# A change to a kernel

A Trainium2 kernel in Tile for eight cores. Each change is traced through the code before it is run; then its result is given, and at the end why.

## The inputs

From the reference program:

~~~python
kernel_name = 'mk_adj_resnorm_d2_adj_256_4a4ca0'
~~~

The reference program's inputs, by name, type and shape, before any split over the cores:

~~~text
x: bfloat16 [64, 256, 256]
adj: bfloat16 [64, 256, 256]
L0_gnn_W: bfloat16 [256, 256]
L0_gnn_b: bfloat16 [256]
L0_gnn_alpha: bfloat16 [1]
L1_gnn_w_se: bfloat16 [3, 256]
L1_gnn_b_se: bfloat16 [3]
L1_gnn_conv1_w: bfloat16 [256, 256, 1]
L1_gnn_bn1_g: bfloat16 [256]
L1_gnn_bn1_b: bfloat16 [256]
L1_gnn_bn1_m: bfloat16 [256]
L1_gnn_bn1_v: bfloat16 [256]
L1_gnn_conv2_w: bfloat16 [256, 256, 17]
L1_gnn_bn2_g: bfloat16 [256]
L1_gnn_bn2_b: bfloat16 [256]
L1_gnn_bn2_m: bfloat16 [256]
L1_gnn_bn2_v: bfloat16 [256]
L1_gnn_w_msg: bfloat16 [256, 256]
L1_gnn_b_msg: bfloat16 [256]
L1_gnn_w_ih: bfloat16 [768, 512]
L1_gnn_b_ih: bfloat16 [768]
L1_gnn_w_hh: bfloat16 [768, 256]
L1_gnn_b_hh: bfloat16 [768]
~~~

## The kernel

This version passes the check below.

~~~python
from concourse import mybir
import concourse.bass as bass
from concourse.masks import make_identity
BF = mybir.dt.bfloat16
F32 = mybir.dt.float32
ALU = mybir.AluOpType
ACT = mybir.ActivationFunctionType
AX = mybir.AxisListType
def input_shard_spec():
    ax = ("core_a", "core_b", "hbm")
    return {"x": (ax, None, None), "adj": (ax, None, None)}
def kernel(tc, ins, outs):
    nc = tc.nc
    V, S, G, T = nc.vector, nc.scalar, nc.gpsimd, nc.tensor
    out = outs[0]
    NB = 8
    from contextlib import ExitStack
    with ExitStack() as es:
        cp = es.enter_context(tc.tile_pool(name="const", bufs=1))
        bp = es.enter_context(tc.tile_pool(name="big", bufs=1))
        op = es.enter_context(tc.tile_pool(name="over", bufs=1))
        wp = es.enter_context(tc.tile_pool(name="wqp", bufs=1))
        sh = es.enter_context(tc.tile_pool(name="shared", bufs=1))
        wk = es.enter_context(tc.tile_pool(name="work", bufs=2))
        sp = es.enter_context(tc.tile_pool(name="small", bufs=3))
        ps = es.enter_context(tc.tile_pool(name="ps", bufs=4, space=bass.MemoryType.PSUM))
        pc = es.enter_context(tc.tile_pool(name="pc", bufs=2, space=bass.MemoryType.PSUM))
        pst = es.enter_context(tc.tile_pool(name="pst", bufs=2, space=bass.MemoryType.PSUM))
        def pbank(shape):
            return ps.tile(shape, F32, name="pb", tag="pb")
        def cbank(shape):
            return pc.tile(shape, F32, name="pc", tag="pc")
        def pbt(shape):
            return pst.tile(shape, BF, name="pt", tag="pt")
        x_sb = op.tile([128, 16, 256], BF, name="x_sb", offset=0)
        adj_sb = op.tile([128, 16, 256], BF, name="adj_sb", offset=8192)
        def load_pair(g):
            for eng, dst, src in ((nc.sync, adj_sb, ins["adj"]), (nc.scalar, x_sb, ins["x"])):
                eng.dma_start(
                    out=dst[:, 4 * g : 4 * g + 4, :].rearrange("p (b t) m -> p b (t m)", t=2),
                    in_=src[2 * g : 2 * g + 2].rearrange("b (p t) m -> p b (t m)", t=2),
                )
        load_pair(0)
        W_raw = sh.tile([128, 2, 256], BF, name="W_raw", offset=0)
        w1_raw = sh.tile([128, 2, 256], BF, name="w1_raw", offset=1024)
        wm_raw = sh.tile([128, 2, 256], BF, name="wm_raw", offset=2048)
        whh_raw = sh.tile([128, 6, 256], BF, name="whh_raw", offset=3072)
        wih_raw = sh.tile([128, 6, 512], BF, name="wih_raw", offset=6144)
        w2_raw = sh.tile([128, 2, 256, 17], BF, name="w2_raw", offset=12288)
        al_b = cp.tile([128, 1], BF, name="al_b")
        nc.sync.dma_start(out=al_b[:], in_=ins["L0_gnn_alpha"][:].partition_broadcast(128))
        nc.sync.dma_start(out=W_raw[:], in_=ins["L0_gnn_W"].rearrange("(c p) f -> p c f", p=128))
        b_bc = cp.tile([128, 256], BF, name="b_bc")
        nc.scalar.dma_start(out=b_bc[:], in_=ins["L0_gnn_b"][:].partition_broadcast(128))
        load_pair(1)
        load_pair(2)
        nc.sync.dma_start(out=wm_raw[:], in_=ins["L1_gnn_w_msg"].rearrange("(c p) f -> p c f", p=128))
        nc.sync.dma_start(out=w1_raw[:], in_=ins["L1_gnn_conv1_w"].rearrange("(c p) f o -> p c (f o)", p=128))
        ident = cp.tile([128, 128], BF, name="ident")
        make_identity(nc, ident[:])
        ones_r = cp.tile([1, 128], BF, name="ones_r")
        V.memset(ones_r[:], 1.0)
        ones_c = cp.tile([128, 1], BF, name="ones_c")
        V.memset(ones_c[:], 1.0)
        mhalf = cp.tile([128, 4], F32, name="mhalf")
        V.memset(mhalf[:], -0.5)
        vrow = cp.tile([32, 128], BF, name="vrow")
        V.memset(vrow[:], 0.0)
        w2v = ins["L1_gnn_conv2_w"].rearrange("(c p) f k -> p c f k", p=128)
        nc.sync.dma_start(
            out=adj_sb[:, 12:16, :].rearrange("p (b t) m -> p b (t m)", t=2),
            in_=ins["adj"][6:8].rearrange("b (p t) m -> p b (t m)", t=2),
        )
        nc.sync.dma_start(
            out=x_sb[:, 12:16, :].rearrange("p (b t) m -> p b (t m)", t=2),
            in_=ins["x"][6:8].rearrange("b (p t) m -> p b (t m)", t=2),
        )
        vo = {}
        r0 = 0
        for nm, c in (
            ("bn1_g", 2),
            ("bn2_g", 2),
            ("bn1_b", 2),
            ("bn2_b", 2),
            ("bn1_m", 2),
            ("bn2_m", 2),
            ("bn1_v", 2),
            ("bn2_v", 2),
            ("b_ih", 6),
            ("b_hh", 6),
        ):
            nc.sync.dma_start(out=vrow[r0 : r0 + c, :], in_=ins["L1_gnn_" + nm].rearrange("(c p) -> c p", p=128))
            vo[nm] = r0
            r0 += c
        wse_raw = cp.tile([3, 256], BF, name="wse_raw")
        nc.sync.dma_start(out=wse_raw[:], in_=ins["L1_gnn_w_se"][:, :])
        bm_row = cp.tile([1, 259], BF, name="bm_row")
        nc.sync.dma_start(out=bm_row[:, 0:256], in_=ins["L1_gnn_b_msg"][:].unsqueeze(0))
        nc.sync.dma_start(out=bm_row[:, 256:259], in_=ins["L1_gnn_b_se"][:].unsqueeze(0))
        for ic in range(2):
            nc.sync.dma_start(
                out=w2_raw[:, :, ic * 128 : ic * 128 + 128, :], in_=w2v[:, :, ic * 128 : ic * 128 + 128, :]
            )
        nc.sync.dma_start(out=whh_raw[:], in_=ins["L1_gnn_w_hh"].rearrange("(c p) f -> p c f", p=128))
        nc.sync.dma_start(out=wih_raw[:], in_=ins["L1_gnn_w_ih"].rearrange("(c p) f -> p c f", p=128))
        al = cp.tile([128, 1], F32, name="al")
        V.tensor_scalar(al[:], al_b[:], 1e-10, None, ALU.max)
        adjT = bp.tile([128, NB, 2, 256], BF, name="adjT")
        x1T = bp.tile([128, 2, NB, 256], BF, name="x1T")
        hP = bp.tile([128, 2, 2, NB, 2, 68], BF, name="hP")
        msg = bp.tile([128, 16, 256], BF, name="msg")
        nmpT = op.tile([128, NB, 2, 256], BF, name="nmpT", offset=0)
        cvT = op.tile([128, NB, 2, 256], BF, name="cvT", offset=8192)
        hPz = hP[:].rearrange("p i e b t c -> p (i e b t) c")
        G.memset(hPz[:, :, 0:2], 0.0)
        G.memset(hPz[:, :, 66:68], 0.0)
        FL = [cp.tile([128, 2, 4, 32], BF, name="FL%d" % g) for g in range(2)]
        FR = [cp.tile([128, 2, 4, 32], BF, name="FR%d" % g) for g in range(2)]
        for g in range(2):
            G.memset(FL[g][:], 0.0)
            G.memset(FR[g][:], 0.0)
            G.memset(FL[g][:, :, :, 14:16], 1.0)
            G.memset(FR[g][:, :, :, 12:14], 1.0)
        def wtrans(raw, oc_n, ic_n, nm, eng):
            t = cp.tile([128, ic_n, oc_n * 128], BF, name=nm)
            step = 2 if oc_n == 2 else 1
            for i0 in range(0, ic_n, step):
                p = pbt([128, step, oc_n * 128])
                for i in range(step):
                    ic = i0 + i
                    for oc in range(oc_n):
                        T.transpose(p[:, i, oc * 128 : oc * 128 + 128], raw[:, oc, ic * 128 : ic * 128 + 128], ident[:])
                if eng is S:
                    S.copy(out=t[:, i0 : i0 + step, :], in_=p[:])
                else:
                    V.tensor_copy(out=t[:, i0 : i0 + step, :], in_=p[:])
            return t
        deg = cp.tile([128, 16], F32, name="deg")
        dinv = cp.tile([128, 16], F32, name="dinv")
        sqd = cp.tile([128, 16], F32, name="sqd")
        asq = cp.tile([128, 16], F32, name="asq")
        def col(t, j):
            return t[:, j : j + 1]
        st = {}
        def l0_t(g):
            pt = pbt([128, 2, 2, 256])
            for b in range(2):
                for mc in range(2):
                    for c in range(2):
                        src = adj_sb[:, 4 * g + 2 * b + c, :].rearrange("p (m t) -> p t m", t=2)[:, mc]
                        T.transpose(pt[:, b, mc, c * 128 : c * 128 + 128], src, ident[:])
            st[g] = dict(pt=pt)
        def l0_deg(g):
            sl = slice(4 * g, 4 * g + 4)
            d0 = sp.tile([128, 4], F32, name="d0")
            if g == 0:
                V.tensor_reduce(out=d0[:], in_=adj_sb[:, 0:4, :], axis=AX.X, op=ALU.add)
            else:
                for j in range(4):
                    junk = wk.tile([128, 256], BF, name="junk")
                    S.activation(junk[:], adj_sb[:, 4 * g + j, :], ACT.Copy, accum_out=d0[:, j : j + 1])
            st["d0", g] = d0
        def l0_inv(g):
            sl = slice(4 * g, 4 * g + 4)
            d0 = st["d0", g]
            V.scalar_tensor_tensor(deg[:, sl], d0[:], 0.0, d0[:], ALU.is_equal, ALU.add)
            G.tensor_tensor(dinv[:, sl], deg[:, sl], mhalf[:], ALU.pow)
        def l0_sq(g):
            sl = slice(4 * g, 4 * g + 4)
            V.tensor_tensor(sqd[:, sl], deg[:, sl], dinv[:, sl], ALU.mult)
            V.tensor_scalar(asq[:, sl], sqd[:, sl], al[:], None, ALU.mult)
        def l0_a(g):
            sl = slice(4 * g, 4 * g + 4)
            pt = st[g]["pt"]
            aD = wk.tile([128, 4, 128], BF, name="aD", bufs=3)
            dS = wk.tile([128, 4, 128], BF, name="dS", bufs=3)
            for j in (2, 3, 0, 1):
                jj = 4 * g + j
                b, c = divmod(j, 2)
                if b:
                    V.tensor_scalar(adjT[:, 2 * g + b, c, :], pt[:, b, c, :], col(dinv, jj), None, ALU.mult)
                else:
                    S.activation(adjT[:, 2 * g + b, c, :], pt[:, b, c, :], ACT.Copy, scale=col(dinv, jj))
            for j in range(4):
                jj = 4 * g + j
                b, c = divmod(j, 2)
                V.scalar_tensor_tensor(
                    aD[:, j, :],
                    ident[:],
                    col(asq, jj),
                    adjT[:, 2 * g + b, c, c * 128 : c * 128 + 128],
                    ALU.mult,
                    ALU.add,
                )
                G.tensor_scalar(dS[:, j, :], ident[:], col(sqd, jj), None, ALU.mult)
            st[g].update(aD=aD, dS=dS)
        def l0_xb(g):
            sl = slice(4 * g, 4 * g + 4)
            xb = wk.tile([128, 4, 256], BF, name="xb")
            V.tensor_tensor(xb[:], x_sb[:, sl, :], b_bc[:].unsqueeze(1).broadcast_to((128, 4, 256)), ALU.add)
            st[g]["xb"] = xb
        def l0_b(g):
            s = st[g]
            hTs = []
            for b in range(2):
                p = pbank([128, 2, 256])
                for fc in range(2):
                    for nb in range(2):
                        for mc in range(2):
                            rhs = (
                                s["aD"][:, 2 * b + mc, :]
                                if mc == nb
                                else adjT[:, 2 * g + b, mc, nb * 128 : nb * 128 + 128]
                            )
                            T.matmul(
                                p[:, fc, nb * 128 : nb * 128 + 128],
                                lhsT=x_sb[:, 4 * g + 2 * b + mc, fc * 128 : fc * 128 + 128],
                                rhs=rhs,
                                start=mc == 0,
                                stop=mc == 1,
                            )
                hT = wk.tile([128, 2, 256], BF, name="hT%d" % b)
                S.copy(out=hT[:], in_=p[:])
                hTs.append(hT)
            s["hTs"] = hTs
        def l0_c(g):
            s = st[g]
            hTs = s["hTs"]
            mv = sp.tile([128, 4, 2], F32, name="mv")
            pys = []
            for b in range(2):
                p = pbank([128, 2, 256])
                for c in range(2):
                    for fc in range(2):
                        T.matmul(
                            p[:, c, :],
                            lhsT=hTs[b][:, fc, c * 128 : c * 128 + 128],
                            rhs=WT[:, fc, :],
                            start=fc == 0,
                            stop=False,
                        )
                    T.matmul(
                        p[:, c, :],
                        lhsT=s["dS"][:, 2 * b + c, :],
                        rhs=s["xb"][:, 2 * b + c, :],
                        start=False,
                        stop=True,
                    )
                for c in range(2):
                    bs = sp.tile([128, 6], F32, name="bs")
                    V.bn_stats(out=bs[:], in_=p[:, c, :])
                    V.bn_aggr(out=mv[:, 2 * b + c, :], in_=bs[:])
                pys.append(p)
            s["mv"], s["pys"] = mv, pys
        def l0_ln(g):
            s = st[g]
            mv, pys = s["mv"], s["pys"]
            rstd = sp.tile([128, 4], F32, name="rstd")
            V.scalar_tensor_tensor(rstd[:], deg[:, 4 * g : 4 * g + 4], 1e-5, mv[:, :, 1], ALU.mult, ALU.add)
            G.tensor_tensor(rstd[:], rstd[:], mhalf[:], ALU.pow)
            nmr = sp.tile([128, 4], F32, name="nmr")
            V.scalar_tensor_tensor(nmr[:], mv[:, :, 0], -1.0, rstd[:], ALU.mult, ALU.mult)
            x1 = wk.tile([128, 4, 256], BF, name="x1")
            for j in range(4):
                S.activation(
                    x1[:, j, :], pys[j // 2][:, j % 2, :], ACT.Identity, bias=nmr[:, j : j + 1], scale=rstd[:, j : j + 1]
                )
            s["x1"] = x1
        def l0_d(g):
            x1 = st[g]["x1"]
            pt = pbt([128, 2, 2, 256])
            for dc in range(2):
                for j in range(4):
                    T.transpose(
                        pt[:, dc, j // 2, (j % 2) * 128 : (j % 2) * 128 + 128], x1[:, j, dc * 128 : dc * 128 + 128], ident[:]
                    )
            V.tensor_copy(out=x1T[:, :, 2 * g : 2 * g + 2, :], in_=pt[:])
        def msgs(g):
            for j in range(4):
                b, c = 2 * g + j // 2, j % 2
                p = pbank([128, 256])
                for dc in range(2):
                    T.matmul(
                        p[:],
                        lhsT=x1T[:, dc, b, c * 128 : c * 128 + 128],
                        rhs=wmT[:, dc, 0:256],
                        start=dc == 0,
                        stop=False,
                    )
                T.matmul(p[:], lhsT=ones_r[:], rhs=bm_row[:, 0:256], start=False, stop=True)
                V.tensor_scalar(msg[:, 2 * b + c, :], p[:], 0.0, col(sqd, 2 * b + c), ALU.max, ALU.mult)
        def conv1(g):
            for oc in range(2):
                p = pbank([128, 4, 64, 2])
                for ic in range(2):
                    T.matmul(
                        p[:],
                        lhsT=w1T[:, ic, oc * 128 : oc * 128 + 128],
                        rhs=x1T[:, ic, 2 * g : 2 * g + 2, :],
                        start=ic == 0,
                        stop=ic == 1,
                    )
                S.activation(
                    hP[:, oc, :, 2 * g : 2 * g + 2, :, 2:66].rearrange("p e b t c -> p (b t) c e"),
                    p[:],
                    ACT.Relu,
                    bias=t1[:, oc : oc + 1],
                    scale=s1[:, oc : oc + 1],
                )
        def adj_s(q4):
            b0 = 4 * q4
            p = pbank([128, 2, 4, 3])
            for q in range(4):
                for c in range(2):
                    for dc in range(2):
                        T.matmul(
                            p[:, c, q, :],
                            lhsT=x1T[:, dc, b0 + q, c * 128 : c * 128 + 128],
                            rhs=wmT[:, dc, 256:259],
                            start=dc == 0,
                            stop=False,
                        )
                    T.matmul(p[:, c, q, :], lhsT=ones_r[:], rhs=bm_row[:, 256:259], start=False, stop=True)
            st["s", q4] = p
        def adj_feat(q4):
            p = st["s", q4]
            L, R = FL[q4], FR[q4]
            s = sp.tile([128, 2, 4, 3], F32, name="s")
            sq = sp.tile([128, 2, 4, 3], F32, name="sq")
            nsq = sp.tile([128, 2, 4, 1], F32, name="nsq")
            V.tensor_copy(out=s[:], in_=p[:])
            V.tensor_copy(out=R[:, :, :, 0:3], in_=s[:])
            V.tensor_tensor(R[:, :, :, 3:6], s[:], R[:, :, :, 0:3], ALU.subtract)
            V.tensor_copy(out=R[:, :, :, 6:12], in_=R[:, :, :, 0:6])
            for i in range(2):
                V.tensor_scalar(L[:, :, :, 3 * i : 3 * i + 3], R[:, :, :, 0:3], 2.0, None, ALU.mult)
                V.tensor_scalar(L[:, :, :, 6 + 3 * i : 9 + 3 * i], R[:, :, :, 3:6], 2.0, None, ALU.mult)
            V.tensor_tensor(sq[:], s[:], s[:], ALU.mult)
            V.tensor_reduce(out=nsq[:], in_=sq[:], axis=AX.X, op=ALU.add, negate=True)
            V.tensor_copy(out=L[:, :, :, 12:13], in_=nsq[:])
            V.tensor_tensor(L[:, :, :, 13:14], nsq[:], L[:, :, :, 12:13], ALU.subtract)
            V.tensor_copy(out=R[:, :, :, 14:16], in_=L[:, :, :, 12:14])
        def adj_tr(q4):
            L, R = FL[q4], FR[q4]
            pt = pbt([128, 2, 2, 128])
            for i, F in enumerate((L, R)):
                for c in range(2):
                    T.transpose(pt[:, i, c, :], F[:, c, :, :].rearrange("p b f -> p (b f)"), ident[:])
            FT = wk.tile([128, 2, 2, 128], BF, name="FT")
            V.tensor_copy(out=FT[:], in_=pt[:])
            st["FT", q4] = FT
        def adj_g(q4, qs):
            FT = st["FT", q4]
            pg = {q: pbank([128, 2, 256]) for q in qs}
            for mc in range(2):
                for q in qs:
                    rs = slice(32 * q, 32 * q + 32)
                    T.matmul(
                        pg[q][:, mc, :],
                        lhsT=FT[rs, 0, mc, :],
                        rhs=FT[rs, 1, :, :],
                        start=True,
                        stop=True,
                        tile_position=(32 * q, 0),
                    )
            for q in qs:
                A = wk.tile([128, 2, 256], BF, name="A")
                S.activation(A[:], pg[q][:], ACT.Exp)
                V.tensor_tensor(A[:], A[:], adjT[:, 4 * q4 + q, :, :], ALU.mult)
                st["A", 4 * q4 + q] = A
        def adj_n(q4, qs):
            for q in qs:
                bb = 4 * q4 + q
                A = st["A", bb]
                p = pbank([128, 2, 256])
                for dc in range(2):
                    for mc in range(2):
                        T.matmul(
                            p[:, dc, :],
                            lhsT=msg[:, 2 * bb + mc, dc * 128 : dc * 128 + 128],
                            rhs=A[:, mc, :],
                            start=mc == 0,
                            stop=mc == 1,
                        )
                S.copy(out=nmpT[:, bb, :, :], in_=p[:])
        wq = wp.tile([128, 2, 37, 256], BF, name="wq", offset=0)
        T0, T2, T1, T3, S02, S13, S01, S23, SA = 0, 5, 9, 13, 17, 21, 25, 29, 33
        pos = {}
        for ph, base in ((0, T0), (2, T2), (1, T1), (3, T3)):
            for i, k in enumerate(range(ph, 17, 4)):
                pos[k] = base + i
        def conv2_weights(ph):
            for n, k in enumerate(range(ph, 17, 4)):
                p = cbank([128, 2, 256])
                for ic in range(2):
                    for oc in range(2):
                        T.matmul(
                            p[:, ic, oc * 128 : oc * 128 + 128],
                            lhsT=w2_raw[:, oc, ic * 128 : ic * 128 + 128, k],
                            rhs=dg2[:, oc, :],
                            start=True,
                            stop=True,
                        )
                if n % 3 == 1:
                    V.tensor_copy(out=wq[:, :, pos[k], :], in_=p[:])
                else:
                    S.copy(out=wq[:, :, pos[k], :], in_=p[:])
        def wsum(d, a, b):
            V.tensor_tensor(wq[:, :, d : d + 4, :], wq[:, :, a : a + 4, :], wq[:, :, b : b + 4, :], ALU.add)
        def taps(base, n5):
            return [base, base + 1, base + 2, base + 3] + ([T0 + 4] if n5 else [])
        def conv2(q4):
            b0 = 4 * q4
            def P(i, sh_=0, n=68):
                return hP[:, :, i // 2, b0 : b0 + 4, i % 2, sh_ : sh_ + n]
            def lt(nm, n):
                return wk.tile([128, 2, 4, 68], BF, name=nm, tag=nm, bufs=1)
            def sub(nm, a, b, n):
                t = lt(nm, n)
                V.tensor_tensor(t[:, :, :, 0:n], a, b, ALU.subtract)
                return t
            L22 = hP[:, :, 1, b0 : b0 + 4, 1, :]
            E1 = sub("E1", P(2), P(3), 68)
            F1 = sub("F1", P(0, 1, 67), P(3, 0, 67), 67)
            L21 = sub("L21", P(1), P(3), 68)
            L23 = sub("L23", P(1, 1, 67), P(3, 0, 67), 67)
            E0 = sub("E0", P(0), P(1), 68)
            F0 = sub("F0", P(2), P(1), 68)
            L11 = sub("L11", E0[:], E1[:], 68)
            L13 = sub("L13", E0[:, :, :, 1:68], E1[:, :, :, 0:67], 67)
            L31 = sub("L31", F0[:, :, :, 0:67], F1[:, :, :, 0:67], 67)
            L33 = sub("L33", F0[:, :, :, 1:68], F1[:, :, :, 0:67], 67)
            def leaf(p, src, tp, oc, stop=True):
                n = 2 * len(tp)
                i = 0
                for ic in range(2):
                    for t, w in enumerate(tp):
                        T.matmul(
                            p,
                            lhsT=wq[:, ic, w, oc * 128 : oc * 128 + 128],
                            rhs=src[:, ic, :, t : t + 64],
                            start=i == 0,
                            stop=stop and i == n - 1,
                        )
                        i += 1
            for oc in range(2):
                pa = cbank([128, 4, 64])
                leaf(pa[:], L22, taps(SA, True), oc)
                m22 = wk.tile([128, 256], BF, name="m22")
                S.copy(out=m22[:], in_=pa[:].rearrange("p b c -> p (b c)"))
                pe = cbank([128, 2, 4, 64])
                leaf(pe[:, 0], E1, taps(S02, True), oc)
                leaf(pe[:, 1], F1, taps(S13, False), oc)
                ex = wk.tile([128, 2, 256], BF, name="ex")
                S.copy(out=ex[:], in_=pe[:].rearrange("p k b c -> p k (b c)"))
                pf = cbank([128, 2, 4, 64])
                leaf(pf[:, 0], L21, taps(S01, True), oc)
                leaf(pf[:, 1], L23, taps(S23, False), oc)
                e2 = wk.tile([128, 2, 256], BF, name="e2")
                S.copy(out=e2[:], in_=pf[:].rearrange("p k b c -> p k (b c)"))
                pq = wk.tile([128, 2, 256], BF, name="pq")
                V.tensor_tensor(pq[:], ex[:], m22[:].unsqueeze(1).broadcast_to((128, 2, 256)), ALU.add)
                rr = wk.tile([128, 2, 2, 256], BF, name="rr")
                for e in range(2):
                    V.tensor_tensor(
                        rr[:, e], pq[:], e2[:, e : e + 1, :].broadcast_to((128, 2, 256)), ALU.add
                    )
                    V.tensor_tensor(
                        rr[:, e].rearrange("p k (b c) -> p k b c", b=4),
                        rr[:, e].rearrange("p k (b c) -> p k b c", b=4),
                        x1T[:, oc, b0 : b0 + 4, :].rearrange("p b (k c e) -> p e k b c", e=2, k=2)[:, e],
                        ALU.add,
                    )
                for e in range(2):
                    po = cbank([128, 2, 4, 64])
                    for k in range(2):
                        src, base, n5 = (((L11, T0, True), (L31, T1, False)), ((L13, T2, False), (L33, T3, False)))[e][k]
                        tp = taps(base, False) + ([T0 + 4] if n5 else [])
                        leaf(po[:, k], src, tp, oc, stop=False)
                        T.matmul(
                            po[:, k].rearrange("p b c -> p (b c)"), lhsT=ident[:], rhs=rr[:, e, k, :], start=False, stop=True
                        )
                    S.activation(
                        cvT[:, b0 : b0 + 4, oc, :].rearrange("p b (k c e) -> p e k b c", e=2, k=2)[:, e],
                        po[:],
                        ACT.Relu,
                        bias=t2[:, oc : oc + 1],
                    )
        def gru(b0, nb):
            bs = slice(b0, b0 + nb)
            src_i = [cvT[:, bs, 0, :], cvT[:, bs, 1, :], nmpT[:, bs, 0, :], nmpT[:, bs, 1, :]]
            src_h = [x1T[:, 0, bs, :], x1T[:, 1, bs, :]]
            def gt(nm):
                return wk.tile([128, nb, 256], BF, name="%s%d" % (nm, b0), tag=nm, padded_shape=[128, 2, 256])
            yT = wk.tile([128, 2, nb, 256], BF, name="yT%d" % b0, tag="yT", padded_shape=[128, 2, 2, 256])
            for dc in range(2):
                def gate(gi, use_i, use_h, bank, stop=True):
                    p = bank([128, nb, 256])
                    o = gi * 256 + dc * 128
                    ops = []
                    if use_h:
                        ops += [(whhT[:, i, o : o + 128], src_h[i]) for i in range(2)]
                    if use_i:
                        ops += [(wihT[:, i, o : o + 128], src_i[i]) for i in (2, 3, 0, 1)]
                    for j, (l, r) in enumerate(ops):
                        T.matmul(p[:], lhsT=l, rhs=r, start=j == 0, stop=stop and j == len(ops) - 1)
                    return p
                pr = gate(0, True, True, pbank)
                r = gt("r")
                S.activation(r[:], pr[:], ACT.Sigmoid, bias=brz[:, dc : dc + 1])
                ph = gate(2, False, True, pbank)
                t = gt("t")
                V.scalar_tensor_tensor(t[:], ph[:], bhn[:, dc : dc + 1], r[:], ALU.add, ALU.mult)
                pn = gate(2, True, False, cbank, stop=False)
                pz = gate(1, True, True, cbank)
                z = gt("z")
                S.activation(z[:], pz[:], ACT.Sigmoid, bias=brz[:, 2 + dc : 3 + dc])
                T.matmul(pn[:], lhsT=ident[:], rhs=t[:], start=False, stop=True)
                n = gt("n")
                S.activation(n[:], pn[:], ACT.Tanh, bias=bin_[:, dc : dc + 1])
                xx = x1T[:, dc, bs, :]
                d = gt("d")
                V.tensor_tensor(d[:], xx, n[:], ALU.subtract)
                V.tensor_tensor(d[:], z[:], d[:], ALU.mult)
                f = gt("f")
                V.tensor_tensor(f[:], xx, n[:], ALU.add)
                V.tensor_tensor(yT[:, dc, :, :], f[:], d[:], ALU.add)
            return yT
        ov = out.rearrange("(r b) (p t) f -> b p r (t f)", r=8, t=2)
        def finish(cc, recv, every, b0, nb, yT):
            nj = 2 * nb
            ob = wk.tile([128, nj, 256], BF, name="ob%d" % b0, tag="ob", padded_shape=[128, 4, 256])
            pt = pst.tile([128, nj, 256], BF, name="pt", tag="pt", padded_shape=[128, 4, 256])
            mv = sp.tile([128, 4, 2], F32, name="mv2")
            for j in range(nj):
                for dc in range(2):
                    T.transpose(
                        pt[:, j, dc * 128 : dc * 128 + 128],
                        yT[:, dc, j // 2, (j % 2) * 128 : (j % 2) * 128 + 128],
                        ident[:],
                    )
                bs = sp.tile([128, 6], F32, name="bs2")
                V.bn_stats(out=bs[:], in_=pt[:, j, :])
                V.bn_aggr(out=mv[:, j, :], in_=bs[:])
            rstd = sp.tile([128, 4], F32, name="rstd2")
            V.tensor_scalar(rstd[:, 0:nj], mv[:, 0:nj, 1], 1e-5, None, ALU.add)
            G.tensor_tensor(rstd[:, 0:nj], rstd[:, 0:nj], mhalf[:, 0:nj], ALU.pow)
            for j in range(nj):
                V.tensor_scalar(
                    ob[:, j, :], pt[:, j, :], mv[:, j, 0:1], rstd[:, j : j + 1], ALU.subtract, ALU.mult
                )
            ev = every[:].rearrange("p r c f -> p r (c f)")
            inc = cc.remote_dma_broadcast_einops(
                ev, ob[:].rearrange("p c f -> p (c f)"), remote_sem=recv, repeat="R p f -> S p R f"
            )
            cc.wait_inc(recv, inc, acquire=[ev])
            for b in range(nb):
                nc.sync.dma_start(
                    out=ov[b0 + b], in_=every[:, :, 2 * b : 2 * b + 2, :].rearrange("p r t f -> p r (t f)")
                )
        with tc.manual_schedule(
            engines={
                mybir.EngineType.PE,
                mybir.EngineType.Activation,
                mybir.EngineType.DVE,
                mybir.EngineType.Pool,
            }
        ):
            l0_deg(0)
            l0_t(0)
            l0_inv(0)
            l0_sq(0)
            l0_a(0)
            WT = wtrans(W_raw, 2, 2, "WT", V)
            l0_xb(0)
            l0_b(0)
            l0_t(1)
            l0_deg(1)
            l0_inv(1)
            l0_sq(1)
            l0_a(1)
            l0_c(0)
            l0_b(1)
            l0_deg(2)
            l0_inv(2)
            l0_t(2)
            l0_xb(1)
            l0_ln(0)
            l0_sq(2)
            l0_c(1)
        wmT = cp.tile([128, 2, 259], BF, name="wmT")
        p = pbt([128, 2, 260])
        for ic in range(2):
            for oc in range(2):
                T.transpose(p[:, ic, oc * 128 : oc * 128 + 128], wm_raw[:, oc, ic * 128 : ic * 128 + 128], ident[:])
            T.transpose(p[:, ic, 256:259], wse_raw[:, ic * 128 : ic * 128 + 128], ident[:3, :3])
        S.copy(out=wmT[:], in_=p[:, :, 0:259])
        w1T = wtrans(w1_raw, 2, 2, "w1T", S)
        l0_d(0)
        l0_a(2)
        l0_xb(2)
        l0_ln(1)
        l0_deg(3)
        pt = pbt([128, 32])
        T.transpose(pt[:], vrow[:], ident[:32, :32])
        cv = cp.tile([128, 32], F32, name="cv")
        V.tensor_copy(out=cv[:], in_=pt[:])
        s12 = cp.tile([128, 4], F32, name="s12")
        t12 = cp.tile([128, 4], F32, name="t12")
        V.tensor_scalar(s12[:], cv[:, vo["bn1_v"] : vo["bn1_v"] + 4], 1e-5, None, ALU.add)
        G.tensor_tensor(s12[:], s12[:], mhalf[:], ALU.pow)
        V.tensor_tensor(s12[:], s12[:], cv[:, vo["bn1_g"] : vo["bn1_g"] + 4], ALU.mult)
        V.tensor_tensor(t12[:], s12[:], cv[:, vo["bn1_m"] : vo["bn1_m"] + 4], ALU.mult)
        V.tensor_tensor(t12[:], cv[:, vo["bn1_b"] : vo["bn1_b"] + 4], t12[:], ALU.subtract)
        s1, s2, t1, t2 = s12[:, 0:2], s12[:, 2:4], t12[:, 0:2], t12[:, 2:4]
        brz = cp.tile([128, 4], F32, name="brz")
        V.tensor_tensor(brz[:], cv[:, vo["b_ih"] : vo["b_ih"] + 4], cv[:, vo["b_hh"] : vo["b_hh"] + 4], ALU.add)
        bin_ = cv[:, vo["b_ih"] + 4 : vo["b_ih"] + 6]
        bhn = cv[:, vo["b_hh"] + 4 : vo["b_hh"] + 6]
        dg2 = cp.tile([128, 2, 128], BF, name="dg2")
        for c in range(2):
            V.tensor_scalar(dg2[:, c, :], ident[:], s2[:, c : c + 1], None, ALU.mult)
        l0_b(2)
        l0_inv(3)
        msgs(0)
        l0_t(3)
        l0_sq(3)
        conv1(0)
        l0_c(2)
        l0_d(1)
        l0_a(3)
        l0_xb(3)
        l0_ln(2)
        conv2_weights(2)
        l0_b(3)
        msgs(1)
        conv1(1)
        l0_c(3)
        adj_s(0)
        conv2_weights(3)
        l0_d(2)
        adj_feat(0)
        l0_ln(3)
        wsum(S23, T2, T3)
        msgs(2)
        adj_tr(0)
        conv1(2)
        conv2_weights(0)
        wsum(S02, T0, T2)
        l0_d(3)
        adj_g(0, (0, 1))
        conv2_weights(1)
        adj_s(1)
        wsum(S01, T0, T1)
        adj_feat(1)
        adj_n(0, (0, 1))
        msgs(3)
        adj_g(0, (2, 3))
        conv1(3)
        wsum(SA, S01, S23)
        wsum(S13, T1, T3)
        adj_n(0, (2, 3))
        adj_tr(1)
        for qs in ((0, 1), (2, 3)):
            adj_g(1, qs)
            adj_n(1, qs)
        whhT = wtrans(whh_raw, 6, 2, "whhT", S)
        wihT = wtrans(wih_raw, 6, 4, "wihT", S)
        ev = [sh.tile([128, 8, 4, 256], BF, name="every%d" % i, offset=16384 * i) for i in range(2)]
        evs = [e[:].rearrange("p r c f -> p r (c f)") for e in ev]
        with tc.collective(replica_groups=[list(range(8))], shared_outs=evs, sems=2) as cc:
            conv2(0)
            finish(cc, cc.sems[0], ev[0], 0, 2, gru(0, 2))
            finish(cc, cc.sems[1], ev[1], 2, 2, gru(2, 2))
        conv2(1)
        ev = [wp.tile([128, 8, 2, 256], BF, name="every%d" % (4 + i), offset=8192 * i) for i in range(4)]
        evs = [e[:].rearrange("p r c f -> p r (c f)") for e in ev]
        with tc.collective(replica_groups=[list(range(8))], shared_outs=evs, sems=4) as cc:
            for i in range(4):
                finish(cc, cc.sems[i], ev[i], 4 + i, 1, gru(4 + i, 1))
~~~

## The check

Each version is built for the chip and then run in the instruction-level simulator with its race detector on. The run must end, and the outputs must be finite and agree with the reference within bounds. A version can fail by a data race, a semaphore race, a deadlock, NaN or inf, wrong values, a read of memory that it has not written, or a refusal by the build. The simulator fills memory that was never written with NaN and refuses most reads of bytes that still belong to an earlier tile. Tile gives a tile its slot at its first write; tiles of one tag take their slots in the order in which the code first writes them, while other ready work may be reordered; a deadlock over slots is found when the kernel is built.

## Change 1, to the kernel above

~~~diff
--- before.py
+++ after.py
@@ -1,5 +1,6 @@
 from concourse import mybir
 import concourse.bass as bass
+from concourse.libnrt import CoreAddress, get_dma_mask_from_physical, logical_to_physical_core_id
 from concourse.masks import make_identity
 BF = mybir.dt.bfloat16
 F32 = mybir.dt.float32
@@ -9,6 +10,9 @@
 def input_shard_spec():
     ax = ("core_a", "core_b", "hbm")
     return {"x": (ax, None, None), "adj": (ax, None, None)}
+def chip_cores(arm):
+    first = arm.logical - arm.logical % 8
+    return [logical_to_physical_core_id(first + r, arm.node_id_4, trn_type="TRN2") for r in range(8)]
 def kernel(tc, ins, outs):
     nc = tc.nc
     V, S, G, T = nc.vector, nc.scalar, nc.gpsimd, nc.tensor
@@ -527,7 +531,7 @@
                 V.tensor_tensor(yT[:, dc, :, :], f[:], d[:], ALU.add)
             return yT
         ov = out.rearrange("(r b) (p t) f -> b p r (t f)", r=8, t=2)
-        def finish(cc, recv, every, b0, nb, yT):
+        def finish(cc, recv, every, b0, nb, yT, p2p=False):
             nj = 2 * nb
             ob = wk.tile([128, nj, 256], BF, name="ob%d" % b0, tag="ob", padded_shape=[128, 4, 256])
             pt = pst.tile([128, nj, 256], BF, name="pt", tag="pt", padded_shape=[128, 4, 256])
@@ -550,10 +554,26 @@
                     ob[:, j, :], pt[:, j, :], mv[:, j, 0:1], rstd[:, j : j + 1], ALU.subtract, ALU.mult
                 )
             ev = every[:].rearrange("p r c f -> p r (c f)")
-            inc = cc.remote_dma_broadcast_einops(
-                ev, ob[:].rearrange("p c f -> p (c f)"), remote_sem=recv, repeat="R p f -> S p R f"
-            )
-            cc.wait_inc(recv, inc, acquire=[ev])
+            obf = ob[:].rearrange("p c f -> p (c f)")
+            if not p2p:
+                inc = cc.remote_dma_broadcast_einops(ev, obf, remote_sem=recv, repeat="R p f -> S p R f")
+                cc.wait_inc(recv, inc, acquire=[ev])
+            else:
+                for arm in tc.SwitchCoreId([mybir.EngineType.Pool]):
+                    phys = chip_cores(arm)
+                    masks = [get_dma_mask_from_physical(c, phys[0]) for c in phys]
+                    me = arm.logical % 8
+                    to = CoreAddress.from_physical(phys[0])
+                    cc.remote_dma(
+                        ev[:, me, :],
+                        obf,
+                        remote_sem=recv,
+                        pid=to.pnc,
+                        routing_id=to.rid,
+                        dma_engine_mask=masks[me],
+                    )
+                    if me == 0:
+                        cc.wait_inc(recv, sum(bin(m).count("1") for m in masks), acquire=[ev])
             for b in range(nb):
                 nc.sync.dma_start(
                     out=ov[b0 + b], in_=every[:, :, 2 * b : 2 * b + 2, :].rearrange("p r t f -> p r (t f)")
@@ -676,5 +696,8 @@
         ev = [wp.tile([128, 8, 2, 256], BF, name="every%d" % (4 + i), offset=8192 * i) for i in range(4)]
         evs = [e[:].rearrange("p r c f -> p r (c f)") for e in ev]
         with tc.collective(replica_groups=[list(range(8))], shared_outs=evs, sems=4) as cc:
+            ys = [gru(4, 1)]
             for i in range(4):
-                finish(cc, cc.sems[i], ev[i], 4 + i, 1, gru(4 + i, 1))
+                if i < 3:
+                    ys.append(gru(5 + i, 1))
+                finish(cc, cc.sems[i], ev[i], 4 + i, 1, ys[i], True)
~~~

### Trace

1. The diff, in order.
 - Import hunk: `CoreAddress`, `get_dma_mask_from_physical` and `logical_to_physical_core_id`.
 - `chip_cores(arm)`: physical ids of the eight cores of the arm's chip. It touches no memory.
 - `finish` signature: gains `p2p=False`.
 - `finish` send: `obf` names the old source view. The old broadcast and its wait stay under `if not p2p`. The new branch has a `tc.SwitchCoreId` on Pool, one `cc.remote_dma` per arm into `ev[:, me, :]`, and a wait under `if me == 0`. It touches `ob`, `every`, `recv`.
 - Last collective: `gru(5 + i, 1)` is traced before `finish` of i, with `True` passed. It touches tags `yT`, `r`, `t`, `z`, `n`, `d`, `f`, `pb`, `pc`, `pt`, `ob`, `mv2`, `bs2`, `rstd2`.

2. `chip_cores`: for arm 0, `first = 0 - 0 % 8 = 0`; for arm 3, `3 - 3 = 0`; for arm 7, `7 - 7 = 0`. All eight arms of one chip compute the same list of eight ids, so `phys[0]` is the same core for all of them, logical core 0 of the group.

3. The first collective calls `finish(cc, cc.sems[0], ev[0], 0, 2, gru(0, 2))` without the seventh argument. It takes the broadcast branch, with `obf` the same expression as before. Batches 0 to 3 of each core's share still go to all eight cores, and each core waits with `acquire=[ev]`. Nothing changes there.

4. Reordered `gru` calls: can the two `yT` slots lock up? `ys[0]` takes slot 0. Trip i=0 writes `ys[1]` in slot 1, and `finish` transposes `ys[0]`. Trip 1 writes `ys[2]`, which needs slot 0; its last readers are the transposes of `finish` 0, traced earlier and needing only `pt`. Trip 2 puts `ys[3]` in slot 1 after `finish` 1 in the same way. Trip 3 skips the append and uses `ys[3]`. At most two `yT` are live. The suspicion closes on `if i < 3` and the two buffers.

5. The other tags inside `gru`: per dc, `pr` and `ph` take two of four `pb` banks, and `pn` and `pz` take the two `pc` banks. `pn` is finished by `T.matmul(pn[:], lhsT=ident[:], rhs=t[:], ...)` after `t`, which needs only `ph` and `r`. All four are drained inside their dc trip. No tile other than `yT` is carried over, so there is no slot cycle. No space is added; `obf` is a view.

6. Shapes of the new transfer: with nb=1, nj=2, `ob` is [128, 2, 256], so `obf` is [128, 512]. `ev` is [128, 8, 512], so `ev[:, me, :]` is [128, 512] for me from 0 to 7. Both sides are SBUF and bf16, with partitions in dim 0. In bytes, `me`=7 ends at 8·1024 = 8192 within the tile, and the fourth tile ends at 32768, inside the 37888 bytes of `wq` (2·37·256·2). Nothing is out of bounds.

7. Semaphore count: the old branch waited on the returned `inc`. The new one waits on `sum(bin(m).count("1") for m in masks)`. Sender `me` uses `masks[me]`, derived from its own id and `phys[0]`, and core 0 sums the same eight masks. If each engine in a mask posts one increment, as the Trainium skill's DMA page describes for engines that take part in a transfer, the total matches. All eight senders' increments are counted, including core 0's own. Each finish uses its own `cc.sems[i]`, i from 0 to 3, so no increments mix. How `remote_dma` posts is not printed; nothing visible contradicts the count.

8. Can a sender write core 0's `every` while core 0 still reads `wq` in `conv2(1)`? The tiles are declared in `shared_outs=evs` of the collective, whose entry handshake covers peers' readiness. Nothing in the diff removes the declaration.

9. Who writes `every` on each core? In the old branch, `repeat="R p f -> S p R f"` fills every slot on every receiver. In the new branch `to = CoreAddress.from_physical(phys[0])` is the only destination.
 - Core 0: eight writes arrive, slots 0 to 7, and the wait covers them. Its `every` is full.
 - Core 3: its own send goes to core 0 at slot 3. No arm names core 3 as destination, and it does not run the wait. Its local `every` gets 0 of 8 slots.
 - Core 7: the same, 0 of 8.

10. Who reads `every` on each core? The loop `for b in range(nb): nc.sync.dma_start(out=ov[b0 + b], in_=every[:, :, 2 * b : 2 * b + 2, :]...)` stands after the if/else, outside `SwitchCoreId` and outside `if me == 0`. Each of the eight cores runs it, for b0 = 4, 5, 6, 7. On core 3 it reads all 128 × 8192 bytes of a tile to which no byte has been delivered.

11. What lies there on core 3? The pool `wp` holds `wq` at offset 0, 37888 bytes, written by `conv2_weights` and `wsum`. `ev[0]` lies on bytes 0 to 8191, which are conv2 taps of the first half; `ev[3]` ends at byte 32767, still inside `wq`. So the read returns folded conv weights of the earlier tile. The values are finite, so NaN is not the mark; the bytes belong to `wq`. The check says that most such reads are refused.

12. Could it close? One route is that the tile counts as written on core 3, since its own `remote_dma` instruction names `ev[:, me, :]` as output; that marks one slot of eight at most in the trace, and the data lands in core 0's memory. Even then the bytes reaching core 3's `out` for batches 4 to 7 are weights instead of results. The other route is that only core 0's run is examined and stale reads elsewhere are overlooked; no printed line shows that. The suspicion stands.

13. Weighing: slots, shapes, addresses and the semaphore count hold as far as the lines show. The read in step 10 happens on seven cores on every schedule, before any comparison of values. A wrong-value finding would come only if that read were let through. The forecast is a refused read of `wq`'s bytes through `every` on a core other than 0, with some remaining chance that only core 0 counts.

Verdict before the run: it reads memory that it has not written, or goes out of bounds (chance of passing: 27 in 100).

### Result

The version read memory that it had not written, or went out of bounds.

~~~text
concourse.bass_interp.WorkerFailure: Worker process crashed during simulation: 2 (exit code 1), 3 (exit code 1), 5 (exit code 1), 6 (exit code 1), 7 (exit code 1), 8 (exit code 1)
Worker 2 raised RuntimeError: Attempt to read data for sbuf tensor every4_1809 (id: 215) accessed memory that's potentially conflicting with
- wq_205 (line 390, id: 38)
(The other workers' errors are in this exception's `raised`, and on stderr.)
~~~

## Why change 1 failed

Another version passed the same check. Against the failing version:

~~~diff
--- before.py
+++ after.py
@@ -36,6 +36,7 @@
             return pc.tile(shape, F32, name="pc", tag="pc")
         def pbt(shape):
             return pst.tile(shape, BF, name="pt", tag="pt")
+        pid = nc.sync.partition_id()
         x_sb = op.tile([128, 16, 256], BF, name="x_sb", offset=0)
         adj_sb = op.tile([128, 16, 256], BF, name="adj_sb", offset=8192)
         def load_pair(g):
@@ -574,10 +575,16 @@
                     )
                     if me == 0:
                         cc.wait_inc(recv, sum(bin(m).count("1") for m in masks), acquire=[ev])
-            for b in range(nb):
-                nc.sync.dma_start(
-                    out=ov[b0 + b], in_=every[:, :, 2 * b : 2 * b + 2, :].rearrange("p r t f -> p r (t f)")
-                )
+            def store():
+                for b in range(nb):
+                    nc.sync.dma_start(
+                        out=ov[b0 + b], in_=every[:, :, 2 * b : 2 * b + 2, :].rearrange("p r t f -> p r (t f)")
+                    )
+            if p2p:
+                with tc.If(pid == 0):
+                    store()
+            else:
+                store()
         with tc.manual_schedule(
             engines={
                 mybir.EngineType.PE,
~~~

The rule comes from the message and the check: the simulator refuses most reads of bytes that still belong to an earlier tile, this store's among them. In the new branch every arm sends to one core, `to = CoreAddress.from_physical(phys[0])`, so all eight slices land in core 0's `every`. The loop `for b in range(nb): nc.sync.dma_start(out=ov[b0 + b], in_=every[...])` stands after the switch and runs on all eight cores.

On the other seven nothing is delivered. Their `wp` bytes from offset 0 still hold `wq`, so the first store, of `every4`, reads `wq`'s bytes. That is the pair the message names; it lists six workers.

Here `cc.wait_inc` itself holds no engine. The store waits for the largest count over the arms, and the join pads the others up to it, so a core without data still proceeds to the read.

The replaced broadcast protected this read: it filled every slot on every receiver, and its wait acquired the whole tile there.

The repair, `pid = nc.sync.partition_id()` and `with tc.If(pid == 0): store()`, removes the read on the seven cores: a cure of that read. Those cores then write no rows for batches 4 to 7. On a chip the failing version would store conv weights in their `out`; whether anything uses that is not printed, and not run.

The trace in hindsight. Steps 9 to 11 decided it: one destination, a store on every core, `wq` beneath. Step 13's seven cores follow from the code; the message lists six workers, and why one is missing is not shown. Steps 7 and 8 rested on what is not printed: how `remote_dma` posts, and the entry handshake. The passing version keeps the sends and the summed count, so the simulator accepts both. The two runs also settle the doubt of step 12: the failing one shows that stale reads on cores other than 0 are examined, and the passing one that batches 4 to 7 of each share need be stored by core 0 only. Step 9 speaks of a wait that is run; the declaration executes nothing, and later reads and writes of `ev` are held. The trace named no second fault.

To carry over. When a broadcast is replaced by sends to one core, check that every later read of the receive buffer is confined to that core. A wait declared in one arm delivers no bytes to the cores that took the others.
